# A change to a kernel

A Trainium2 kernel in raw Bass. Each change is traced through the code before it is run; then its result is given, and at the end why.

## The inputs

The reference program's inputs, by name, type and shape:

~~~text
x: float32 [64, 256, 256]
ctx_768: float32 [64, 120, 192]
L0_xattn_Wq: float32 [256, 256]
L0_xattn_Wk: float32 [192, 256]
L0_xattn_Wv: float32 [192, 256]
L0_xattn_Wo: float32 [256, 256]
L0_xattn_bo: float32 [256]
L0_ffn_ln1_g: float32 [256]
L0_ffn_ln1_b: float32 [256]
L0_ffn_w1: float32 [1024, 256]
L0_ffn_b1: float32 [1024]
L0_ffn_ln2_g: float32 [1024]
L0_ffn_ln2_b: float32 [1024]
L0_ffn_w2: float32 [256, 1024]
L0_ffn_b2: float32 [256]
~~~

## The kernel

This version passes the check below. Parts that the changes do not touch are left out, as marked.

~~~python
from contextlib import ExitStack
import numpy as np
import concourse.bass as bass
from concourse import mybir
P = 128
ALU = mybir.AluOpType
ACT = mybir.ActivationFunctionType
AX = mybir.AxisListType
F32 = mybir.dt.float32
F16 = mybir.dt.float16
BF16 = mybir.dt.bfloat16
HEADS = 8
LN_EPS = 1e-5
QMAX = 127.0
CLIP = 1e-5
MAGIC = 12582912.0
def live(b, n):
    return not isinstance(b, int) or 0 <= b < n
def after(eng, sem, count):
    if not (isinstance(count, int) and count <= 0):
        eng.wait_ge(sem, count)
def steps(eng, first, last, skew_first, skew_last, body):
    for i in range(first, skew_first):
        body(i, i % 2)
    with eng.Fori(skew_first, skew_last - 1, 2) as i:
        for p in range(2):
            body(i + p, p)
    for i in range(skew_last, last):
        body(i, i % 2)
def xattn_ffn(nc, x, ctx_kv, wq, wk, wv, wo, bo, ln1_g, ln1_b, w1, b1, ln2_g, ln2_b, w2, b2, out):
    NB, ROWS, D = x.shape
    _, KV, DC = ctx_kv.shape
    F = w1.shape[0]
    T = ROWS // P
    C = D // P
    CP = DC // 2
    FC = F // P
    HD = D // HEADS
    HC = HEADS // C
    SCALE = float(HD) ** -0.5
    TERMS = 3 * HD
    STACK = TERMS + 2
    NBIAS = 6
    with ExitStack() as ctx:
        def sb(name, shape, dt=F32, scope=ctx):
            return scope.enter_context(nc.sbuf_tensor(name, shape, dt))
        def sem(name):
            return ctx.enter_context(nc.semaphore(name))
        banks = ctx.enter_context(nc.psum_tensor("banks", [P, 8, 512], F32))
        bank = [banks[:, n, :] for n in range(4)]
        pair_a = banks[:, 4:6, :]
        pair_b = banks[:, 6:8, :]
        ident = sb("ident", [P, P])
        ident_h = sb("ident_h", [P, P], F16)
        ident_b = sb("ident_b", [P, P], BF16)
# ... lines 56 to 59 left out
        wo_sb = sb("wo_sb", [P, C, D])
        wk_sb = sb("wk_sb", [CP, 2, D])
        wv_sb = sb("wv_sb", [CP, 2, D])
        bo_bc = sb("bo_bc", [P, D])
        neg_half = sb("neg_half", [P, 2 * T])
# ... lines 65 to 105 left out
        x_loaded = [sem(f"x_loaded{p}") for p in range(2)]
        ctx_loaded = [sem(f"ctx_loaded{p}") for p in range(2)]
        stats_done = sem("stats_done")
        pool_chain = sem("pool_chain")
        xn_done = sem("xn_done")
        xt_ps = sem("xt_ps")
        xt_done = sem("xt_done")
        ctxt_ps = sem("ctxt_ps")
        ctxt_done = sem("ctxt_done")
        q_ps = sem("q_ps")
        qhi_done = sem("qhi_done")
        qlo_done = sem("qlo_done")
        k_ps = sem("k_ps")
        v_ps = sem("v_ps")
        khi_done = sem("khi_done")
        klo_done = sem("klo_done")
        v_done = sem("v_done")
        stacked = [sem(f"stacked{p}") for p in range(2)]
        max_ps = sem("max_ps")
# ... lines 125 to 139 left out
        y_ps = sem("y_ps")
        x1_done = sem("x1_done")
        x1_stats = sem("x1_stats")
        x1_chain = sem("x1_chain")
# ... lines 144 to 156 left out
        res_loaded = [sem(f"res_loaded{p}") for p in range(2)]
        xt_p = bank[0][:, :].rearrange("p (c n) -> p c n", c=C)
        y_p = bank[0][:, :].rearrange("p (t n) -> p t n", t=T)
        q_p = bank[1][:, :].rearrange("p (c n) -> p c n", c=C)
        spread_p = bank[1][:, :].rearrange("p (c n) -> p c n", c=C)
        ctxt_p = bank[2][0:CP, 0:2 * KV].rearrange("p (c n) -> p c n", c=2)
        nmt_p = bank[2][0:2 * HEADS, 0:ROWS // 2].bitcast(F16)
        v_p = bank[2][0:KV, 512 - D:512]
        k_p = bank[3][:, 0:C * KV].rearrange("p (c n) -> p c n", c=C)
        sum_p = bank[3][:, 512 - ROWS:512]
        s_p = pair_a
        sc_p = pair_b
        o_p = pair_b[:, 0, :].rearrange("p (c n) -> p c n", c=C)
        N_CONST = 5 + C
        with nc.Block() as block:
            @block.sync
            def _(sp):
                for dst, src in (
                    (wq_sb[:, :, :], wq.rearrange("(c p) n -> p c n", p=P)),
                    (wk_sb[:, :, :], wk.rearrange("(c p) n -> p c n", p=CP)),
                    (wv_sb[:, :, :], wv.rearrange("(c p) n -> p c n", p=CP)),
                    (wo_sb[:, :, :], wo.rearrange("(c p) n -> p c n", p=P)),
                    (bo_bc[:, :], bo.rearrange("(a n) -> a n", a=1).to_broadcast([P, D])),
                ):
                    sp.dma_start(dst, src).then_inc(s_load, 16)
                for dst, src in (
                    (w1_raw[:, :, :], w1.rearrange("(c p) n -> p c n", p=P)),
                    (w2_raw[:, :, :], w2.rearrange("(c p) n -> p c n", p=P)),
                    (b1_row[:, :], b1.rearrange("(a n) -> a n", a=1)),
                ):
                    sp.dma_start(dst, src).then_inc(w_load, 16)
                for dst, src in ((g1_bc, ln1_g), (b1n_bc, ln1_b), (g2_bc, ln2_g), (b2n_bc, ln2_b), (b2_bc, b2)):
                    n = src.shape[0]
                    sp.dma_start(dst[:, :], src.rearrange("(a n) -> a n", a=1).to_broadcast([P, n])).then_inc(rows_load, 16)
                sp.wait_ge(s_load, 16 * 5)
            @block.gpsimd
            def _(pool):
                n = 0
                for m in (ident, ident_h, ident_b):
                    pool.memset(m[:, :], 0.0).then_inc(s_id, 1)
                    n += 1
                    pool.wait_ge(s_id, n)
                    pool.affine_select(out=m[:, :], in_=m[:, :], compare_op=ALU.not_equal, fill=1.0,
                                       base=0, pattern=[[-1, P]], channel_multiplier=1).then_inc(s_id, 1)
                    n += 1
                pool.memset(eps_t[:, :], LN_EPS).then_inc(s_const, 1)
                pool.memset(q_max[:, :], QMAX).then_inc(s_const, 1)
                pool.memset(neg_half[:, :], -0.5).then_inc(s_const, 1)
                pool.memset(neg_one[:, :], -1.0).then_inc(s_const, 1)
                pool.memset(spread[:, :, :], 0.0).then_inc(s_id, 1)
                n += 1
                for c in range(C):
                    for j in range(HC):
                        pool.wait_ge(s_id, n)
                        v = spread[:, c, 32 * j:32 * j + 32]
                        pool.affine_select(out=v, in_=v, compare_op=ALU.not_equal, fill=1.0,
                                           base=-(32 * j + 16 * c), pattern=[[0, 32]],
                                           channel_multiplier=1).then_inc(s_id, 1)
                        n += 1
                pool.wait_ge(s_id, n)
            @block.vector
            def _(dve):
                dve.memset(ones[:, :], 1.0).then_inc(s_const, 1)
                dve.memset(sum_sel[:, :, :], 0.0).then_inc(s_sel, 1)
                dve.wait_ge(s_sel, 1)
                for c in range(C):
                    dve.memset(sum_sel[:, c, 16 * c:16 * c + 16], 1.0).then_inc(s_const, 1)
        with nc.Block() as block:
            @block.sync
            def _(sp):
                sp.wait_ge(s_b1, 4)
                for n, part in enumerate((0, 1, 2, 0, 1, 0)):
                    sp.dma_start(bias_mov[n:n + 1, :], b1_part[0:1, part, :]).then_inc(rows_load, 16)
                sp.wait_ge(rows_load, 16 * (5 + NBIAS))
            @block.vector
            def _(dve):
                dve.wait_ge(w_load, 16 * 3)
                dve.tensor_copy(b1_part[:, 0, :], b1_row[:, :]).then_inc(s_b1, 1)
                dve.wait_ge(s_b1, 1)
                dve.tensor_tensor(b1_res[:, :], b1_row[:, :], b1_part[:, 0, :], ALU.subtract).then_inc(s_b1, 1)
                dve.wait_ge(s_b1, 2)
                dve.tensor_copy(b1_part[:, 1, :], b1_res[:, :]).then_inc(s_b1, 1)
                dve.wait_ge(s_b1, 3)
                dve.tensor_tensor(b1_part[:, 2, :], b1_res[:, :], b1_part[:, 1, :], ALU.subtract).then_inc(s_b1, 1)
                for m, w in enumerate((w1_raw, w2_raw)):
                    dve.tensor_reduce(w_abs[:, m:m + 1], w[:, :, :], AX.XY, ALU.add,
                                      apply_absolute_value=True).then_inc(s_prep, 1)
                dve.wait_ge(s_wtr, 1)
                dve.tensor_scalar(w_mean[:, :], bank[0][:, 0:2], 1.0 / (F * D), CLIP, ALU.mult, ALU.max).then_inc(s_prep, 1)
                dve.wait_ge(s_prep, 3)
                dve.reciprocal(w_inv[:, :], w_mean[:, :]).then_inc(s_prep, 1)
                dve.tensor_scalar(dq_w[:, :], w_mean[:, :], 1.0 / QMAX, None, ALU.mult).then_inc(s_prep, 1)
                dve.wait_ge(s_prep, 5)
                dve.tensor_scalar(inv_dq1[:, :], w_inv[:, 0:1], QMAX, None, ALU.mult).then_inc(s_prep, 1)
                for m, (w, wt) in enumerate(((w1_raw, w1_q), (w2_raw, w2_q))):
                    dve.tensor_scalar(w[:, :, :], w[:, :, :], w_inv[:, m:m + 1], MAGIC, ALU.mult, ALU.add).then_inc(s_prep, 1)
                    dve.wait_ge(s_prep, 7 + 3 * m)
                    dve.tensor_scalar(w[:, :, :], w[:, :, :], MAGIC, 1.0, ALU.subtract, ALU.min).then_inc(s_prep, 1)
                    dve.wait_ge(s_prep, 8 + 3 * m)
                    dve.tensor_scalar(wt[:, :, :], w[:, :, :], -1.0, None, ALU.max).then_inc(s_prep, 1)
                n = 0
                for c in range(C):
                    n += 1
                    dve.wait_ge(s_wtr, n + 1)
                    dve.tensor_copy(w1_t[:, c, :], bank[n % 2][:, :].bitcast(BF16)).then_inc(s_wcp, 1)
                for g in range(2):
                    n += 1
                    dve.wait_ge(s_wtr, n + 1)
                    dve.tensor_copy(w2_t[:, 4 * g:4 * g + 4, :].rearrange("p f n -> p (f n)"),
                                    bank[n % 2][:, :].bitcast(BF16)).then_inc(s_wcp, 1)
            @block.tensor
            def _(pe):
                pe.wait_ge(s_prep, 2)
                pe.matmul(bank[0][:, 0:2], ones[:, :], w_abs[:, :], start=True, stop=True).then_inc(s_wtr, 1)
                pe.wait_ge(s_prep, 12)
                n = 0
                for c in range(C):
                    n += 1
                    if n > 2:
                        pe.wait_ge(s_wcp, n - 2)
                    for f in range(FC):
                        mm = pe.transpose(bank[n % 2][:, 64 * f:64 * f + 64].bitcast(BF16),
                                          w1_q[:, f, c * P:(c + 1) * P], ident_b[:, :])
                    mm.then_inc(s_wtr, 1)
                for g in range(2):
                    n += 1
                    pe.wait_ge(s_wcp, n - 2)
                    for f in range(4):
                        for c in range(C):
                            o = 64 * (2 * f + c)
                            mm = pe.transpose(bank[n % 2][:, o:o + 64].bitcast(BF16),
                                              w2_q[:, c, (4 * g + f) * P:(4 * g + f + 1) * P], ident_b[:, :])
                    mm.then_inc(s_wtr, 1)
        prep_mem.close()
        attn_mem = ctx.enter_context(ExitStack())
        x_in = sb("x_in", [P, 2, T, D], scope=attn_mem)
        ctx_in = sb("ctx_in", [KV, 2, DC], scope=attn_mem)
        x_st = sb("x_st", [P, 2, T, 6], scope=attn_mem)
        x_mv = sb("x_mv", [P, 2, T, 2], scope=attn_mem)
        x_ve = sb("x_ve", [P, 2, T], scope=attn_mem)
        x_r = sb("x_r", [P, 2, T], scope=attn_mem)
        x_nm = sb("x_nm", [P, 2, T], scope=attn_mem)
        xn = sb("xn", [P, 2, T, D], scope=attn_mem)
        xt = sb("xt", [P, 2, C, ROWS], scope=attn_mem)
        ctx_t = sb("ctx_t", [CP, 2, 2, KV], scope=attn_mem)
        parts = sb("parts", [P, 2, 4, C, ROWS], F16, scope=attn_mem)
        v_sb = sb("v_sb", [KV, 2, D], scope=attn_mem)
        stack = sb("stack", [STACK, 2, 2, HC, C, ROWS], F16, scope=attn_mem)
        neg_max = sb("neg_max", [P, 2, T, HEADS], scope=attn_mem)
        nm_part = sb("nm_part", [P, 2, T, 2 * HEADS], F16, scope=attn_mem)
        nm_t = sb("nm_t", [2 * HEADS, 2, ROWS], F16, scope=attn_mem)
        probs = sb("probs", [KV, 2, HEADS, ROWS], scope=attn_mem)
        inv_sum = sb("inv_sum", [P, 2, ROWS], scope=attn_mem)
        o_t = sb("o_t", [P, 2, C, ROWS], scope=attn_mem)
# ... lines 311 to 329 left out
        A0, A1, L0, L1 = -5, NB + 3, 4, NB - 6
        def left(b):
            return min(b, NB) if isinstance(b, int) else b
        with nc.Block() as block:
            @block.sync
            def _(sp):
                def restack(b, p):
                    if isinstance(b, int) and b == 0:
                        sp.wait_ge(qlo_done, 1)
                    else:
                        sp.wait_ge(max_done, (b - 1) * T + 1)
                    for n, (q, k) in enumerate(((0, 2), (1, 2), (0, 3))):
                        for j in range(HC):
                            sp.dma_start(stack[HD * n:HD * n + HD, p, :, j, :, :],
                                         parts[HD * j:HD * j + HD, p, q:k + 1:k - q, :, :]).then_inc(stacked[p], 16)
                def step(i, p):
                    q = 1 - p
                    if live(i + 2, NB):
                        restack(i + 2, p)
                    b = i - 1
                    if live(b, NB):
                        sp.wait_ge(x1_done, b + 1)
                        sp.dma_start(out[b].rearrange("(t p) n -> p t n", p=P), xr[:, q, :, :]).then_inc(x1_stored[q], 16)
                    if live(i, NB):
                        if not live(i + 2, NB):
                            after(sp, h_centred, i - 1)
                        after(sp, x1_stored[p], (i - p) * 8)
                        sp.dma_start(xr[:, p, :, :], x[i].rearrange("(t p) n -> p t n", p=P)).then_inc(xr_loaded[p], 16)
                    b = i + 4
                    if live(b, NB):
                        after(sp, ctxt_ps, b - 1)
                        sp.dma_start(ctx_in[:, p, :], ctx_kv[b]).then_inc(ctx_loaded[p], 16)
                sp.wait_ge(stack_ready, 4)
                steps(sp, A0, A1, L0, L1, step)
                for p in range(2):
                    sp.wait_ge(x1_stored[p], NB * 8)
            @block.gpsimd
            def _(pool):
                def load(b, p):
                    after(pool, xn_done, b - 1)
                    pool.dma_start(x_in[:, p, :, :], x[b].rearrange("(t p) n -> p t n", p=P)).then_inc(x_loaded[p], 16)
                def step(i, p):
# ... lines 372 to 381 left out
                    if live(b, NB):
                        pool.wait_ge(stats_done, b + 1)
                        pool.tensor_tensor(x_r[:, p, :], x_ve[:, p, :], neg_half[:, 0:T], ALU.pow).then_inc(pool_chain, 1)
                        after(pool, xt_ps, b - 1)
                        pool.wait_ge(pool_chain, b + 1)
                    c = i - 3
# ... lines 388 to 392 left out
                    if live(b, NB):
                        for t in range(T):
                            last = pool.tensor_scalar(xn[:, p, t, :], x_in[:, p, t, :], x_nm[:, p, t:t + 1],
                                                      x_r[:, p, t:t + 1], ALU.add, ALU.mult)
                        last.then_inc(xn_done, 1)
                    b = i - 3
                    if live(b, NB):
# ... lines 400 to 405 left out
                        last.then_inc(hq_done, 1)
                        pool.wait_ge(split_chain, b * 5 + 2)
                        pool.tensor_tensor(h_res[:, q, :], h_a[:, q, :], bias_p[:, q, :, 0], ALU.subtract).then_inc(split_chain, 1)
                        pool.wait_ge(split_chain, b * 5 + 3)
                        pool.tensor_tensor(bias_p[:, q, :, 3:5], h_res[:, q, :].unsqueeze(2).to_broadcast([P, T, 2]),
                                           ones[:, 0:2 * T].rearrange("p (t n) -> p t n", t=T), ALU.mult).then_inc(split_chain, 1)
                        pool.wait_ge(split_chain, b * 5 + 4)
                        pool.tensor_tensor(h_res2[:, q, :], h_res[:, q, :], bias_p[:, q, :, 3], ALU.subtract).then_inc(split_chain, 1)
                        pool.wait_ge(split_chain, b * 5 + 5)
                        pool.tensor_tensor(bias_p[:, q, :, 5], h_res2[:, q, :], ones[:, 0:T], ALU.mult).then_inc(bias_done, 1)
                    b = i - 1
                    if live(b, NB):
                        pool.wait_ge(x1_norm, b + 1)
                        pool.tensor_tensor(f_r1[:, q, :], f_ve[:, q, :], neg_half[:, 0:T], ALU.pow).then_inc(f_chain, 1)
                        pool.wait_ge(f_chain, b * 6 + 1)
                        pool.tensor_tensor(f_sq[:, q, :], f_r1[:, q, :], f_r1[:, q, :], ALU.mult).then_inc(f_chain, 1)
                        pool.wait_ge(f_chain, b * 6 + 2)
                        pool.tensor_tensor(f_v2[:, q, :], f_sq[:, q, :], f_mv[:, q, :, 1], ALU.mult).then_inc(f_chain, 1)
                        pool.wait_ge(f_chain, b * 6 + 3)
                        pool.tensor_tensor(f_e2[:, q, :], f_v2[:, q, :], eps_t[:, :], ALU.add).then_inc(f_chain, 1)
                        pool.wait_ge(f_chain, b * 6 + 4)
                        pool.tensor_tensor(f_r2[:, q, :], f_e2[:, q, :], neg_half[:, 0:T], ALU.pow).then_inc(f_chain, 1)
                        pool.wait_ge(f_chain, b * 6 + 5)
                        pool.tensor_tensor(f_r[:, q, :], f_r1[:, q, :], f_r2[:, q, :], ALU.mult).then_inc(f_chain, 1)
                steps(pool, A0, A1, L0, L1, step)
            @block.vector
            def _(dve):
                for p in range(2):
                    dve.memset(stack[:, p, 1, :, :, :], 1.0).then_inc(stack_ready, 1)
                    dve.memset(parts[:, p, 2:4, :, KV:ROWS], 0.0).then_inc(stack_ready, 1)
                dve.wait_ge(s_const, N_CONST)
                def step(i, p):
                    q = 1 - p
                    def negated_max(b, q, t):
                        dve.wait_ge(max_ps, b * T + t + 1)
                        dve.tensor_reduce(neg_max[:, q, t, :].rearrange("p (h g) -> p g h", g=C),
                                          s_p[:, :, 0:HC * KV].rearrange("p g (h k) -> p g h k", h=HC),
                                          AX.X, ALU.max, negate=True).then_inc(max_done, 1)
                    b = i + 2
                    if live(b, NB):
                        dve.wait_ge(khi_done, b + 1)
                        dve.tensor_tensor(parts[:, p, 3, :, 0:KV], k_p, parts[:, p, 2, :, 0:KV], ALU.subtract).then_inc(klo_done, 1)
                    b = i + 4
                    if live(b, NB):
                        dve.wait_ge(x_loaded[p], (b - p) * 8 + 16)
                        after(dve, xn_done, b - 1)
                        for t in range(T):
                            last = dve.bn_stats(x_st[:, p, t, :], x_in[:, p, t, :])
                        last.then_inc(dve_chain, 1)
                    b = i + 2
                    if live(b, NB):
                        if live(i + 4, NB):
                            dve.wait_ge(dve_chain, i + 5)
                        dve.wait_ge(qhi_done, b + 1)
                        dve.tensor_tensor(parts[:, p, 1, :, :], q_p, parts[:, p, 0, :, :], ALU.subtract).then_inc(qlo_done, 1)
                    b = i + 4
                    if live(b, NB):
                        if not live(i + 2, NB):
                            dve.wait_ge(dve_chain, b + 1)
                        for t in range(T):
                            last = dve.bn_aggr(x_mv[:, p, t, :], x_st[:, p, t, :])
                        last.then_inc(aggr_done, 1)
                    if live(b, NB):
                        dve.wait_ge(aggr_done, b + 1)
                        dve.tensor_scalar(x_nm[:, p, :], x_mv[:, p, :, 0], -1.0, None, ALU.mult)
                        dve.tensor_scalar(x_ve[:, p, :], x_mv[:, p, :, 1], LN_EPS, None, ALU.add).then_inc(stats_done, 1)
                    if live(i + 1, NB):
                        negated_max(i + 1, q, 0)
                    c = i - 2
                    if live(c, NB):
                        dve.wait_ge(h_centred, c + 1)
                        dve.wait_ge(f_chain, c * 6 + 6)
                        for t in range(T):
                            last = dve.scalar_tensor_tensor(out=h[:, p, t, :], in0=h[:, p, t, :],
                                                            scalar=f_r[:, p, t:t + 1], in1=b1n_bc[:, :],
                                                            op0=ALU.mult, op1=ALU.add)
                        last.then_inc(h_chain, 1)
                    b = i - 1
                    if live(b, NB):
                        dve.wait_ge(xr_done, b + 1)
                        dve.wait_ge(y_ps, b + 1)
                        for t in range(T):
                            last = dve.tensor_tensor(xr[:, q, t, :], y_p[:, t, :], xr[:, q, t, :], ALU.add)
                        last.then_inc(x1_done, 1)
                    b = i + 1
                    if live(b, NB):
                        negated_max(b, q, 1)
                        after(dve, nmt_ps, b - 1)
                        dve.wait_ge(max_done, b * T + T)
                        dve.tensor_copy(nm_part[:, q, :, 0:HEADS], neg_max[:, q, :, :]).then_inc(nm_done, 1)
                        dve.wait_ge(nm_done, b * 2 + 1)
                        dve.tensor_tensor(nm_part[:, q, :, HEADS:2 * HEADS], neg_max[:, q, :, :],
                                          nm_part[:, q, :, 0:HEADS], ALU.subtract).then_inc(nm_done, 1)
                    if live(c, NB):
                        dve.wait_ge(h_chain, c * 3 + 1)
                        dve.tensor_reduce(h_max[:, p, :], h[:, p, :, :], AX.X, ALU.max,
                                          apply_absolute_value=True).then_inc(h_chain, 1)
                    if live(i, NB):
                        dve.wait_ge(o_ps, i + 1)
                        dve.reciprocal(inv_sum[:, p, :], sum_p).then_inc(inv_done, 1)
                    if live(c, NB):
                        dve.wait_ge(h_chain, c * 3 + 2)
                        dve.tensor_scalar(h_clip[:, p, :], h_max[:, p, :], CLIP, None, ALU.max).then_inc(h_chain, 1)
                    b = i - 3
                    if live(b, NB):
                        dve.wait_ge(bias_done, b + 1)
                        dve.tensor_tensor(bias_row[:, b, :, :], bias_p[:, q, :, :],
                                          ones[:, 0:T * NBIAS].rearrange("p (t n) -> p t n", t=T), ALU.mult).then_inc(bias_kept, 1)
                    if live(c, NB):
                        dve.wait_ge(h_chain, c * 3 + 3)
                        dve.reciprocal(h_inv[:, p, :], h_clip[:, p, :]).then_inc(h_scales, 1)
                        dve.tensor_tensor(h_dq[:, c, :], h_clip[:, p, :], dq_w[:, 0:1].to_broadcast([P, T]), ALU.mult)
                    b = i - 1
                    if live(b, NB):
                        dve.wait_ge(x1_done, b + 1)
                        after(dve, f_chain, (b - 1) * 6)
                        for t in range(T):
                            last = dve.bn_stats(f_st[:, q, t, :], xr[:, q, t, :])
                        last.then_inc(x1_stats, 1)
                    if live(i, NB):
                        if live(b, NB):
                            dve.wait_ge(x1_stats, b + 1)
                        dve.wait_ge(ot_done, i + 1)
                        dve.wait_ge(spread_ps, i + 1)
                        dve.tensor_tensor(o_t[:, p, :, :], spread_p, o_t[:, p, :, :], ALU.mult).then_inc(on_done, 1)
                    if live(b, NB):
                        if not live(i, NB):
                            dve.wait_ge(x1_stats, b + 1)
                        for t in range(T):
                            last = dve.bn_aggr(f_mv[:, q, t, :], f_st[:, q, t, :])
                        last.then_inc(x1_chain, 1)
                        dve.wait_ge(x1_chain, b + 1)
                        dve.tensor_scalar(f_ve[:, q, :], f_mv[:, q, :, 1], LN_EPS, None, ALU.add).then_inc(x1_norm, 1)
                        after(dve, hq_cast, b - 1)
                        for t in range(T):
                            last = dve.scalar_tensor_tensor(out=h[:, q, t, :], in0=xr[:, q, t, :],
                                                            scalar=f_mv[:, q, t, 0:1], in1=g1_bc[:, :],
                                                            op0=ALU.subtract, op1=ALU.mult)
                        last.then_inc(h_centred, 1)
                steps(dve, A0, A1, L0, L1, step)
            @block.scalar
            def _(act):
                def exps(b, p, units):
                    for u in units:
                        if u == 0:
                            after(act, o_ps, b - 1)
                        act.wait_ge(sc_ps, b * 4 + u + 1)
                        act.activation(probs[:, p, 2 * u:2 * u + 2, :],
                                       sc_p[0:KV, u % 2, :].rearrange("p (h n) -> p h n", h=2),
                                       ACT.Exp, scale=SCALE).then_inc(probs_done, 1)
                def step(i, p):
                    q = 1 - p
                    b = i + 2
                    if live(b, NB):
                        after(act, stacked[p], (b - p) * 96)
                        act.wait_ge(k_ps, b + 1)
                        act.activation(parts[:, p, 2, :, 0:KV], k_p, ACT.Copy).then_inc(khi_done, 1)
                        act.wait_ge(q_ps, b + 1)
                        act.activation(parts[:, p, 0, :, :], q_p, ACT.Copy).then_inc(qhi_done, 1)
                    if live(i, NB):
                        exps(i, p, (0, 1, 2, 3))
                    if live(i, NB):
                        after(act, y_ps, i - 1)
                        act.wait_ge(ov_ps, i + 1)
                        act.activation(o_t[:, p, :, :], o_p, ACT.Copy).then_inc(ot_done, 1)
                    b = i + 1
                    if live(b, NB):
                        after(act, sc_ps, 4 * (b - 1))
                        after(act, nm_stacked[q], (b - q) * 16)
                        act.wait_ge(nmt_ps, b + 1)
                        act.activation(nm_t[:, q, :], nmt_p, ACT.Copy).then_inc(nmt_done, 1)
                        act.wait_ge(nmt_done, b + 1)
                        for n in range(2):
                            r = TERMS + n
                            act.dma_start(stack[r:r + 1, q, 0, :, :, :],
                                          nm_t[n * HEADS:(n + 1) * HEADS, q, :]).then_inc(nm_stacked[q], 16)
                    b = i - 3
                    if live(b, NB):
                        act.wait_ge(hq_done, b + 1)
                        act.activation(hq[:, b, :, :], h[:, q, :, :], ACT.Copy, bias=-MAGIC).then_inc(hq_cast, 1)
                    b = i + 2
                    if live(b, NB):
                        act.wait_ge(v_ps, b + 1)
                        act.activation(v_sb[:, p, :], v_p, ACT.Copy).then_inc(v_done, 1)
                    b = i + 3
                    if live(b, NB):
                        act.wait_ge(xt_ps, b + 1)
                        act.activation(xt[:, q, :, :], xt_p, ACT.Copy).then_inc(xt_done, 1)
                        act.wait_ge(ctxt_ps, b + 1)
                        act.activation(ctx_t[:, q, :, :], ctxt_p, ACT.Copy).then_inc(ctxt_done, 1)
                steps(act, A0, A1, L0, L1, step)
            @block.tensor
            def _(pe):
                def scores(b, p, units):
                    for u in units:
                        if u == 0:
                            pe.wait_ge(nm_stacked[p], (b - p) * 16 + 32)
                            after(pe, ot_done, b)
                        after(pe, probs_done, b * 4 + u - 1)
                        for n in range(2):
                            h = 2 * u + n
                            last = pe.matmul(sc_p[0:KV, u % 2, n * ROWS:(n + 1) * ROWS],
                                             stack[:, p, 1, h % HC, h // HC, 0:KV], stack[:, p, 0, h % HC, h // HC, :],
                                             start=True, stop=True)
                        last.then_inc(sc_ps, 1)
                def maxima(b, p, t):
                    if t == 0:
                        pe.wait_ge(stacked[p], (b - p) * 96 + 192)
                    after(pe, max_done, b * T + t)
                    for h in range(HEADS):
                        last = pe.matmul(s_p[:, h // HC, (h % HC) * KV:(h % HC + 1) * KV],
                                         stack[0:TERMS, p, 0, h % HC, h // HC, t * P:(t + 1) * P],
                                         stack[0:TERMS, p, 1, h % HC, h // HC, 0:KV], start=True, stop=True)
                    last.then_inc(max_ps, 1)
                pe.wait_ge(stack_ready, 4)
                def step(i, p):
                    q = 1 - p
                    b = i + 2
                    if live(b, NB):
                        after(pe, inv_done, left(b - 2))
                        after(pe, klo_done, b)
                        pe.wait_ge(ctxt_done, b + 1)
                        for m in range(C):
                            for c in range(2):
                                last = pe.matmul(k_p[:, m, :], wk_sb[:, c, m * P:(m + 1) * P], ctx_t[:, p, c, :],
                                                 start=(c == 0), stop=(c == 1))
                        last.then_inc(k_ps, 1)
                        after(pe, on_done, left(b - 2))
                        after(pe, qlo_done, b)
                        pe.wait_ge(xt_done, b + 1)
                        for m in range(C):
                            for c in range(C):
                                last = pe.matmul(q_p[:, m, :], wq_sb[:, c, m * P:(m + 1) * P],
                                                 xt[:, p, c, :], start=(c == 0), stop=(c == C - 1))
                        last.then_inc(q_ps, 1)
                    if live(i, NB):
                        scores(i, p, (0, 1))
                    b = i - 1
                    if live(b, NB):
                        after(pe, xt_done, left(b + 4))
                        pe.wait_ge(on_done, b + 1)
                        for t in range(T):
                            for c in range(C):
                                last = pe.matmul(y_p[:, t, :], o_t[:, q, c, t * P:(t + 1) * P],
                                                 wo_sb[:, c, :], start=(c == 0), stop=(c == C - 1))
                        last.then_inc(y_ps, 1)
                    if live(i, NB):
                        scores(i, p, (2, 3))
                    if live(i + 1, NB):
                        maxima(i + 1, q, 0)
                    if live(i, NB):
                        pe.wait_ge(v_done, i + 1)
                        pe.wait_ge(probs_done, i * 4 + 4)
                        for c in range(C):
                            for j in range(HC):
                                h = HC * c + j
                                last = pe.matmul(o_p[32 * j:32 * j + 32, c, :], v_sb[:, p, h * HD:(h + 1) * HD],
                                                 probs[:, p, h, :], start=True, stop=True, skip_group_check=True)
                        last.then_inc(ov_ps, 1)
                    if live(i + 1, NB):
                        maxima(i + 1, q, 1)
                    if live(i, NB):
                        after(pe, klo_done, left(i + 3))
                        for c in range(C):
                            for j in range(HC):
                                last = pe.matmul(sum_p[32 * j:32 * j + 32, :], sum_sel[0:KV, c, :],
                                                 probs[:, p, HC * c + j, :], start=(c == 0),
                                                 stop=(c == C - 1), skip_group_check=True)
                        last.then_inc(o_ps, 1)
                    b = i + 1
                    if live(b, NB):
                        after(pe, ctxt_done, left(b + 2))
                        pe.wait_ge(nm_done, b * 2 + 2)
                        for t in range(T):
                            last = pe.transpose(nmt_p[:, t * P:(t + 1) * P], nm_part[:, q, t, :], ident_h[:, :])
                        last.then_inc(nmt_ps, 1)
                    b = i + 2
                    if live(b, NB):
                        after(pe, nmt_done, b)
                        pe.wait_ge(ctxt_done, b + 1)
                        for c in range(2):
                            last = pe.matmul(v_p, ctx_t[:, p, c, :], wv_sb[:, c, :],
                                             start=(c == 0), stop=(c == 1))
                        last.then_inc(v_ps, 1)
                    if live(i, NB):
                        after(pe, qlo_done, left(i + 3))
                        pe.wait_ge(inv_done, i + 1)
                        for c in range(C):
                            last = pe.matmul(spread_p[:, c, :], spread[:, c, :], inv_sum[:, p, :],
                                             start=True, stop=True)
                        last.then_inc(spread_ps, 1)
                    b = i + 3
                    if live(b, NB):
                        pe.wait_ge(xn_done, b + 1)
                        after(pe, xt_done, b)
                        after(pe, x1_done, b - 3)
                        for c in range(C):
                            for t in range(T):
                                last = pe.transpose(xt_p[:, c, t * P:(t + 1) * P],
                                                    xn[:, q, t, c * P:(c + 1) * P], ident[:, :])
                        last.then_inc(xt_ps, 1)
                        after(pe, v_done, b)
                        pe.wait_ge(ctx_loaded[q], (b - q) * 8 + 16)
                        for c in range(2):
                            last = pe.transpose(ctxt_p[:, c, :], ctx_in[:, q, c * CP:(c + 1) * CP],
                                                ident[0:KV, 0:KV])
                        last.then_inc(ctxt_ps, 1)
                steps(pe, A0, A1, L0, L1, step)
        attn_mem.close()
        NT = NB * T
        bias_st = sb("bias_st", [NBIAS, 2, P], BF16)
        h_t = sb("h_t", [P, 2, C, P], BF16)
        g = sb("g", [P, 2, F])
        g_sum = sb("g_sum", [P, 2])
        g_nm = sb("g_nm", [P, 2])
        g_dev = sb("g_dev", [P, 2, F], BF16)
        g_ssq = sb("g_ssq", [P, 2])
        g_ve = sb("g_ve", [P, 2])
        g_r = sb("g_r", [P, 2])
        gn = sb("gn", [P, 2, F])
        g_max = sb("g_max", [P, 2])
        g_clip = sb("g_clip", [P, 2])
        g_inv = sb("g_inv", [P, 2])
        g_qs = sb("g_qs", [P, 2])
        g_dq = sb("g_dq", [P, 2])
        g_t = sb("g_t", [P, 2, FC, P], BF16)
        res = sb("res", [P, 2, D])
        ht_ps = sem("ht_ps")
        ht_done = sem("ht_done")
        u_ps = sem("u_ps")
        gelu_done = sem("gelu_done")
        gnm_done = sem("gnm_done")
        ssq_done = sem("ssq_done")
        gve_done = sem("gve_done")
        gr_done = sem("gr_done")
        g_centred = sem("g_centred")
        g_chain = sem("g_chain")
        g_scales = sem("g_scales")
        gdq_done = sem("gdq_done")
        gqs_done = sem("gqs_done")
        gq_done = sem("gq_done")
        res_done = sem("res_done")
        gt_ps = sem("gt_ps")
        gt_done = sem("gt_done")
        y2_ps = sem("y2_ps")
        out_done = sem("out_done")
        stored = [sem(f"stored{p}") for p in range(2)]
        gt_p = banks[:, 0:2, :].rearrange("p g (f n) -> p (g f) n", n=P)
        y2_p = bank[2][:, 0:D]
        ht_p = bank[3][:, 0:C * P // 2].bitcast(BF16).rearrange("p (c n) -> p c n", c=C)
        biast_p = bank[3][0:NBIAS, 512 - P:512]
        u_p = [pair_a.rearrange("p a n -> p (a n)"), pair_b.rearrange("p a n -> p (a n)")]
        out_rows = out.rearrange("b (t p) n -> (b t) p n", p=P)
        A0, A1, L0, L1 = -4, NT + 2, 4, NT - 4
        with nc.Block() as block:
            @block.sync
            def _(sp):
                def step(j, p):
                    if live(j - 2, NT):
                        sp.wait_ge(out_done, j - 1)
                        sp.dma_start(out_rows[j - 2], res[:, p, :]).then_inc(stored[p], 16)
                    if live(j, NT):
                        after(sp, stored[p], (j - p) * 8)
                        sp.dma_start(res[:, p, :], out_rows[j]).then_inc(res_loaded[p], 16)
                steps(sp, A0, A1, L0, L1, step)
                for p in range(2):
                    sp.wait_ge(stored[p], NT * 8)
            @block.gpsimd
            def _(pool):
                def step(j, p):
                    q = 1 - p
                    if live(j + 2, NT):
                        after(pool, g_chain, j * 3 + 1)
                        pool.wait_ge(gve_done, j + 3)
                        pool.tensor_tensor(g_r[:, p:p + 1], g_ve[:, p:p + 1], neg_half[:, 0:1], ALU.pow).then_inc(gr_done, 1)
                    if live(j - 1, NT):
                        pool.wait_ge(res_loaded[q], (j - 1 - q) * 8 + 16)
                        pool.tensor_tensor(res[:, q, :], res[:, q, :], b2_bc[:, :], ALU.add).then_inc(res_done, 1)
                    if live(j, NT):
                        pool.wait_ge(g_scales, j + 1)
                        pool.tensor_tensor(g_qs[:, p:p + 1], g_inv[:, p:p + 1], q_max[:, 0:1], ALU.mult).then_inc(gqs_done, 1)
                        pool.wait_ge(gqs_done, j + 1)
                        pool.tensor_tensor(g_dq[:, p:p + 1], g_clip[:, p:p + 1], dq_w[:, 1:2], ALU.mult).then_inc(gdq_done, 1)
                        pool.tensor_scalar(gn[:, p, :], gn[:, p, :], g_qs[:, p:p + 1], MAGIC,
                                           ALU.mult, ALU.add).then_inc(gq_done, 1)
                steps(pool, A0, A1, L0, L1, step)
            @block.vector
            def _(dve):
                def step(j, p):
                    q = 1 - p
                    if live(j, NT):
                        dve.wait_ge(g_centred, j + 1)
                        dve.wait_ge(gr_done, j + 1)
                        dve.scalar_tensor_tensor(out=gn[:, p, :], in0=gn[:, p, :], scalar=g_r[:, p:p + 1],
                                                 in1=b2n_bc[:, :], op0=ALU.mult, op1=ALU.add).then_inc(g_chain, 1)
                    if live(j - 2, NT):
                        dve.wait_ge(res_done, j - 1)
                        dve.wait_ge(gdq_done, j - 1)
                        dve.wait_ge(y2_ps, j - 1)
                        dve.scalar_tensor_tensor(out=res[:, p, :], in0=y2_p, scalar=g_dq[:, p:p + 1],
                                                 in1=res[:, p, :], op0=ALU.mult, op1=ALU.add).then_inc(out_done, 1)
                    if live(j, NT):
                        dve.wait_ge(g_chain, j * 3 + 1)
                        dve.tensor_reduce(g_max[:, p:p + 1], gn[:, p, :], AX.X, ALU.max,
                                          apply_absolute_value=True).then_inc(g_chain, 1)
                    if live(j + 1, NT):
                        after(dve, gt_ps, j)
                        dve.wait_ge(gnm_done, j + 2)
                        dve.scalar_tensor_tensor(out=gn[:, q, :], in0=g[:, q, :], scalar=g_nm[:, q:q + 1],
                                                 in1=g2_bc[:, :], op0=ALU.add, op1=ALU.mult).then_inc(g_centred, 1)
                    if live(j, NT):
                        dve.wait_ge(g_chain, j * 3 + 2)
                        dve.tensor_scalar(g_clip[:, p:p + 1], g_max[:, p:p + 1], CLIP, None, ALU.max).then_inc(g_chain, 1)
                        dve.wait_ge(g_chain, j * 3 + 3)
                        dve.reciprocal(g_inv[:, p:p + 1], g_clip[:, p:p + 1]).then_inc(g_scales, 1)
                steps(dve, A0, A1, L0, L1, step)
            @block.scalar
            def _(act):
                def step(j, p):
                    q = 1 - p
                    b = j + 2
                    if live(b, NT):
                        after(act, g_centred, b - 1)
                        act.wait_ge(u_ps, b + 1)
                        act.activation(g[:, p, :], u_p[p], ACT.Gelu, scale=h_dq_rows[:, b, :],
                                       accum_out=g_sum[:, p:p + 1]).then_inc(gelu_done, 1)
                        act.wait_ge(gelu_done, b + 1)
                        act.activation(g_nm[:, p:p + 1], g_sum[:, p:p + 1], ACT.Copy, scale=-1.0 / F).then_inc(gnm_done, 1)
                        act.wait_ge(gnm_done, b + 1)
                        act.activation(g_dev[:, p, :], g[:, p, :], ACT.Square, bias=g_nm[:, p:p + 1],
                                       accum_out=g_ssq[:, p:p + 1]).then_inc(ssq_done, 1)
                        after(act, gr_done, b - 1)
                        act.wait_ge(ssq_done, b + 1)
                        act.activation(g_ve[:, p:p + 1], g_ssq[:, p:p + 1], ACT.Identity, bias=eps_t[:, 0:1],
                                       scale=1.0 / F).then_inc(gve_done, 1)
                    b = j - 1
                    if live(b, NT):
                        act.wait_ge(gt_ps, b + 1)
                        after(act, y2_ps, b - 1)
                        act.activation(g_t[:, q, :, :], gt_p, ACT.Copy, bias=-MAGIC).then_inc(gt_done, 1)
                    b = j + 4
                    if live(b, NT):
                        act.wait_ge(ht_ps, b + 1)
                        after(act, u_ps, b - 1)
                        act.activation(h_t[:, p, :, :], ht_p, ACT.Copy)
                        act.activation(bias_st[:, p, :], biast_p, ACT.Copy).then_inc(ht_done, 1)
                steps(act, A0, A1, L0, L1, step)
            @block.tensor
            def _(pe):
                def step(j, p):
                    q = 1 - p
                    b = j + 3
                    if live(b, NT):
                        pe.wait_ge(ht_done, b + 1)
                        after(pe, gelu_done, b - 1)
                        for n in range(F // 512):
                            cols = slice(n * 512, (n + 1) * 512)
                            for c in range(C):
                                pe.matmul(u_p[q][:, cols], h_t[:, q, c, :], w1_t[:, c, cols],
                                          start=(c == 0), stop=False)
                            last = pe.matmul(u_p[q][:, cols], bias_st[:, q, :], bias_mov[:, cols],
                                             start=False, stop=True)
                        last.then_inc(u_ps, 1)
                    b = j + 4
                    if live(b, NT):
                        after(pe, ht_done, b)
                        for c in range(C):
                            pe.transpose(ht_p[:, c, :], hq_rows[:, b, c * P:(c + 1) * P], ident_b[:, :])
                        pe.matmul(biast_p, bias_rows[:, b, :], ident_b[:, :], start=True, stop=True).then_inc(ht_ps, 1)
                    b = j - 1
                    if live(b, NT):
                        pe.wait_ge(gq_done, b + 1)
                        after(pe, gt_done, b)
                        for f in range(FC):
                            last = pe.transpose(gt_p[:, f, :], gn[:, q, f * P:(f + 1) * P], ident[:, :])
                        last.then_inc(gt_ps, 1)
                        pe.wait_ge(gt_done, b + 1)
                        after(pe, out_done, b)
                        for f in range(FC):
                            last = pe.matmul(y2_p, g_t[:, q, f, :], w2_t[:, f, :],
                                             start=(f == 0), stop=(f == FC - 1))
                        last.then_inc(y2_ps, 1)
                steps(pe, A0, A1, L0, L1, step)
INS = ["x", "ctx_768", "L0_xattn_Wq", "L0_xattn_Wk", "L0_xattn_Wv", "L0_xattn_Wo", "L0_xattn_bo",
       "L0_ffn_ln1_g", "L0_ffn_ln1_b", "L0_ffn_w1", "L0_ffn_b1", "L0_ffn_ln2_g", "L0_ffn_ln2_b",
       "L0_ffn_w2", "L0_ffn_b2"]
def kernel(**inputs):
# ... lines 893 to 896 left out
    for name in INS:
        a = np.ascontiguousarray(inputs[name])
        arrays[f"in_{name}"] = a
        args.append(nc.dram_tensor(f"in_{name}", a.shape, mybir.dt.from_np(a.dtype), kind="ExternalInput").ap())
    out = nc.dram_tensor("out", inputs["x"].shape, F32, kind="ExternalOutput").ap()
# ... lines 902 to 905 left out
~~~

## The check

Each version is built for the chip and then run in the instruction-level simulator with its race detector on. The run must end, and the outputs must be finite and agree with the reference within bounds. A version can fail by a data race, a semaphore race, a deadlock, NaN or inf, wrong values, a read of memory that it has not written, or a refusal by the build. The simulator fills memory that was never written with NaN and refuses most reads of bytes that still belong to an earlier tile.

## Change 1, to the kernel above

~~~diff
--- before.py
+++ after.py
@@ -568,6 +568,12 @@
                         after(act, y_ps, i - 1)
                         act.wait_ge(ov_ps, i + 1)
                         act.activation(o_t[:, p, :, :], o_p, ACT.Copy).then_inc(ot_done, 1)
+                    b = i + 3
+                    if live(b, NB):
+                        act.wait_ge(ctxt_ps, b + 1)
+                        act.activation(ctx_t[:, q, :, :], ctxt_p, ACT.Copy).then_inc(ctxt_done, 1)
+                        act.wait_ge(xt_ps, b + 1)
+                        act.activation(xt[:, q, :, :], xt_p, ACT.Copy).then_inc(xt_done, 1)
                     b = i + 1
                     if live(b, NB):
                         after(act, sc_ps, 4 * (b - 1))
@@ -587,12 +593,6 @@
                     if live(b, NB):
                         act.wait_ge(v_ps, b + 1)
                         act.activation(v_sb[:, p, :], v_p, ACT.Copy).then_inc(v_done, 1)
-                    b = i + 3
-                    if live(b, NB):
-                        act.wait_ge(xt_ps, b + 1)
-                        act.activation(xt[:, q, :, :], xt_p, ACT.Copy).then_inc(xt_done, 1)
-                        act.wait_ge(ctxt_ps, b + 1)
-                        act.activation(ctx_t[:, q, :, :], ctxt_p, ACT.Copy).then_inc(ctxt_done, 1)
                 steps(act, A0, A1, L0, L1, step)
             @block.tensor
             def _(pe):
@@ -672,9 +672,25 @@
                                                  probs[:, p, HC * c + j, :], start=(c == 0),
                                                  stop=(c == C - 1), skip_group_check=True)
                         last.then_inc(o_ps, 1)
+                    b = i + 3
+                    if live(b, NB):
+                        after(pe, v_done, b - 1)
+                        pe.wait_ge(ctx_loaded[q], (b - q) * 8 + 16)
+                        for c in range(2):
+                            last = pe.transpose(ctxt_p[:, c, :], ctx_in[:, q, c * CP:(c + 1) * CP],
+                                                ident[0:KV, 0:KV])
+                        last.then_inc(ctxt_ps, 1)
+                        pe.wait_ge(xn_done, b + 1)
+                        after(pe, xt_done, b)
+                        after(pe, x1_done, b - 3)
+                        for c in range(C):
+                            for t in range(T):
+                                last = pe.transpose(xt_p[:, c, t * P:(t + 1) * P],
+                                                    xn[:, q, t, c * P:(c + 1) * P], ident[:, :])
+                        last.then_inc(xt_ps, 1)
                     b = i + 1
                     if live(b, NB):
-                        after(pe, ctxt_done, left(b + 2))
+                        after(pe, ctxt_done, left(b + 3))
                         pe.wait_ge(nm_done, b * 2 + 2)
                         for t in range(T):
                             last = pe.transpose(nmt_p[:, t * P:(t + 1) * P], nm_part[:, q, t, :], ident_h[:, :])
@@ -682,7 +698,7 @@
                     b = i + 2
                     if live(b, NB):
                         after(pe, nmt_done, b)
-                        pe.wait_ge(ctxt_done, b + 1)
+                        pe.wait_ge(ctxt_done, left(b + 2))
                         for c in range(2):
                             last = pe.matmul(v_p, ctx_t[:, p, c, :], wv_sb[:, c, :],
                                              start=(c == 0), stop=(c == 1))
@@ -694,22 +710,6 @@
                             last = pe.matmul(spread_p[:, c, :], spread[:, c, :], inv_sum[:, p, :],
                                              start=True, stop=True)
                         last.then_inc(spread_ps, 1)
-                    b = i + 3
-                    if live(b, NB):
-                        pe.wait_ge(xn_done, b + 1)
-                        after(pe, xt_done, b)
-                        after(pe, x1_done, b - 3)
-                        for c in range(C):
-                            for t in range(T):
-                                last = pe.transpose(xt_p[:, c, t * P:(t + 1) * P],
-                                                    xn[:, q, t, c * P:(c + 1) * P], ident[:, :])
-                        last.then_inc(xt_ps, 1)
-                        after(pe, v_done, b)
-                        pe.wait_ge(ctx_loaded[q], (b - q) * 8 + 16)
-                        for c in range(2):
-                            last = pe.transpose(ctxt_p[:, c, :], ctx_in[:, q, c * CP:(c + 1) * CP],
-                                                ident[0:KV, 0:KV])
-                        last.then_inc(ctxt_ps, 1)
                 steps(pe, A0, A1, L0, L1, step)
         attn_mem.close()
         NT = NB * T
~~~

### Trace

1. Hunks.
- H1: ScalarE's `b = i + 3` copies move up behind the `o_t` copy, `ctx_t` first, then `xt`; banks 2 and 0; `ctxt_ps`, `xt_ps`, `ctxt_done`, `xt_done`.
- H2: the old ScalarE block at the end of the step goes.
- H3: TensorE's `b = i + 3` transposes move up behind the `sum_p` matmuls, ctx first; `v_done` count goes from `b` to `b - 1`. The `nmt_p` guard becomes `ctxt_done >= left(i + 4)`.
- H4: the `v_p` guard becomes `ctxt_done >= left(i + 4)`.
- H5: the old TensorE block goes; its waits all reappear in H3.

2. Bank 2 holds `ctxt_p`, `nmt_p` and `v_p`, all from partition 0, so they share a quadrant, and the first two share columns. New TensorE order in step i: ctxt(i+3), nmt(i+1), v(i+2). ScalarE reads them in the same order.

3. Can ctxt(i+3) overwrite bank 2 under an earlier read? `after(pe, v_done, b - 1)` is `v_done >= i + 2`: the copy of batch i+1, made in ScalarE step i-1, the last bank 2 read of that step. Step -3: count -1, skipped, nothing read yet. Step -2: count 0, skipped; the ctxt(0) copy was waited on only if a block with that wait ran in step -3. Batches -2 and -1 are not live there, so `nmt` and `v` blocks did not run.

4. Following that gap. Step -2 on TensorE begins with the `b = i + 2 = 0` block: `pe.wait_ge(ctxt_done, b + 1)` is `ctxt_done >= 1`, ahead of ctxt(1). The read of ctxt(0) has completed. Step -1: `v_done >= 1`, the v(0) copy, whose matmul waited for `ctxt_done >= 2`. The gap is shut. The nmt copy of step i-1 is covered by `after(pe, nmt_done, b)` in front of that step's `v_p` matmul.

5. nmt(i+1) waits for `ctxt_done >= i + 4`, the copy of batch i+3 in this step; v(i+2) waits for it too, plus `nmt_done >= i + 2`. Tail: i = NB-3 has no ctxt block, and `left` gives NB, reached in step NB-4. Does nmt(NB-2) then collide with the v(NB-2) copy of step NB-4? The wait `v_done >= b - 1` is absent in that step. Earlier in step i, `pe.wait_ge(v_done, i + 1)` covers only batch i = NB-3. The batch NB-2 copy needs `v_done >= NB-1`.

6. Other routes for that pair. TensorE step NB-3 starts with the q matmul of batch NB-1 and later runs `scores(i, p, (2, 3))` with `probs_done >= 4i + 1`, then `pe.wait_ge(probs_done, i * 4 + 4)`. Those exps run in ScalarE step NB-3, after the v copy of step NB-4 on the same queue. The Trainium skill, PSUM — Partial Sum Buffer, calls that queue strict FIFO, with instruction-attached increments firing on completion. In the passing code this pair was guarded by `ctxt_done`, likewise a later ScalarE instruction's increment. The PSUM read precedes several later completed activations, so the order holds; same for i = NB-2.

7. Bank 0: xt(i+3) waits `xt_done >= i + 3` and `x1_done >= i`, the read of y(i-1), written earlier in this step. y of step i+1 waits `xt_done >= left(i + 4)`, unchanged. Does `x1_done >= i` now close a cycle? VectorE step i reaches that add after `negated_max(i + 1, q, 0)` and `y_ps`, both issued earlier on TensorE. No cycle there.

8. `xn_done >= i + 4` comes from GpSimd; the lines setting its batch offset (372 to 381, 388 to 392) are left out. VectorE makes stats of batch i+4 in step i, so xn(i+3) can be produced from step i-1's statistics; its printed wait `xt_ps >= b - 1` names batch i+1, long done.

9. Cycle TensorE–ScalarE? ScalarE step i: ot copy needs `ov_ps`, then `ctxt_ps`, `xt_ps`, then `nmt_ps`, `v_ps`: TensorE's issue order. `ctx_loaded` for i+3 comes from SP step i-1, after `restack(i + 1)`, `x1_done >= i - 1`; none needs TensorE's later work. SP's reload waits `ctxt_ps >= b - 1`, met earlier now.

10. SBUF reuse. `ctx_t[:, q]` gets batch i+3 in step i; its last reader is v(i+1) in TensorE step i-1, and `ctxt_ps >= i + 4` comes from a later matmul; matmuls complete in program order. `xt[:, q]` was read by q(i+1), also step i-1. v(i+2) reads slot p, untouched.

11. Weighing. No printed line yields a race or cycle. The riskiest access is ctxt(i+3) into bank 2, closed by `after(pe, v_done, b - 1)`; the tail pair of step 6 rests on ScalarE queue order via `probs_done`. A pass is expected, with residual risk in the omitted GpSimd lines.

Verdict before the run: it passes the check (chance of passing: 77 in 100).

### Result

The version passed the check.

## Why change 1 passed

A near version failed with a data race:

~~~text
PsumBankConflict: PSUM bank conflict (core 0): Activation READ(banks) and the earlier PE WRITE(banks) both use PSUM bank 2, partitions 0-31, and nothing orders them: the earlier instruction is PE instruction #55 and engine Activation is only synchronized with PE instructions through #49.
Prior Instruction I-2319 :  PE Matmult out=[dt.float32@banks_set+1280:[[4096, 120], [1, 256]]] in=[dt.float32@wv_sb_set+256:[[512, 96], [1, 256]], dt.float32@ctx_t_set+120:[[480, 96], [1, 120]]] start_tensor_calc=False stop_tensor_calc=True tile_size=(128, 128) tile_position=(0, 0)  update:S[v_ps]++1
[cut]
~~~

From that version to this one:

~~~diff
--- before.py
+++ after.py
@@ -699,5 +699,5 @@
                     if live(b, NB):
                         after(pe, nmt_done, b)
-                        pe.wait_ge(ctxt_done, b + 1)
+                        pe.wait_ge(ctxt_done, left(b + 2))
                         for c in range(2):
                             last = pe.matmul(v_p, ctx_t[:, p, c, :], wv_sb[:, c, :],
~~~

The weak spot is bank 2 in TensorE step -2. The `ctxt_p` transposes now precede the `v_p` matmul, so ScalarE's copy of ctxt(i+3) can overlap the write of v(i+2). Normally the `nmt_p` block has already waited `ctxt_done >= left(b + 3)`. At i = -2 that block (batch -1) is not live, and `after(pe, nmt_done, b)` is skipped at count 0. Only `pe.wait_ge(ctxt_done, left(b + 2))`, count 2, holds v(0) until the ctxt(1) copy completes.

The near version waits `b + 1`, count 1, met by ctxt(0). Its message names the closing `v_p` matmul: `banks_set+1280` = 2·512 + 256, and `ctx_t_set+120` is slot 0, c = 1. With C = T = 2 and FC = 8, the weight preparation issues 33 TensorE instructions, step -3 six, k and q eight. That makes #49 the last ctxt(1) transpose and, after four `xt_p` transposes, #55 the end of v(0). The unnamed read is likely the `ctx_t` copy.

The columns are disjoint (0–239 against 256–511). The Trainium skill, PSUM — Partial Sum Buffer, states that two engines on one bank and quadrant collide regardless of address; the message agrees. The original kernel was safe with `b + 1` because its `ctxt_p` transposes came last, behind `after(pe, v_done, b)`. On the chip: not run.

The trace in hindsight. Step 6 has two slips that leave its conclusion standing: step NB-3 starts with the k matmul, not the q matmul, and in the passing code the tail pair was guarded directly by `after(pe, v_done, b)` at the end of step NB-4, count NB-1, and not by `ctxt_done` alone. Step 5 holds the deciding fact, that v(i+2) waits for `ctxt_done >= i + 4`, and step 4 used its count of 2 for v(0). Neither set v(0) against the ctxt(1) copy in step -2, the one trip where that line is the sole guard, and step 11 ranked `after(pe, v_done, b - 1)` as the riskiest place instead. Step 8 rested on left-out GpSimd lines for `xn_done`; the run ended, so no cycle lies there. The tail pair of steps 5 and 6, ordered through `probs_done` and ScalarE queue order, raised no conflict in the simulator; on the chip it is not run.

To carry over. When a PSUM write and its copy move earlier in a skewed loop, recheck every later writer of that bank on the prologue trips: where a block is not yet live, the wait it carries is absent, and the next writer's own count, or an earlier wait on its engine, must cover the newly earlier read.
